# A change to a kernel

A Trainium2 kernel in raw Bass. Each change is traced through the code before it is run; then its result is given, and at the end why.

## The inputs

From the reference program:

~~~python
kernel_name = 'mk_macaron_d1_jaxref_r4_5dcc6d'
~~~

The reference program's inputs, by name, type and shape:

~~~text
L0_attn_x: float32 [2, 2048, 256]
L0_attn_Wq: float32 [256, 256]
L0_attn_bq: float32 [256]
L0_attn_Wk: float32 [256, 256]
L0_attn_bk: float32 [256]
L0_attn_Wv: float32 [256, 256]
L0_attn_bv: float32 [256]
L0_attn_Wo: float32 [256, 256]
L0_attn_bo: float32 [256]
L0_ffn_router_w: float32 [4, 256]
L0_ffn_rn_g: float32 [256]
L0_ffn_rn_b: float32 [256]
L0_ffn_w1: float32 [4, 256, 512]
L0_ffn_ln_g: float32 [4, 512]
L0_ffn_ln_b: float32 [4, 512]
L0_ffn_w2: float32 [4, 512, 256]
L0_ffn_on_g: float32 [256]
L0_ffn_on_b: float32 [256]
~~~

## The kernel

This version passes the check below. Parts that the changes do not touch are left out, as marked.

~~~python
from contextlib import ExitStack
import concourse.bass as bass
from concourse import mybir
ALU = mybir.AluOpType
ACT = mybir.ActivationFunctionType
AX = mybir.AxisListType
F32 = mybir.dt.float32
F16 = mybir.dt.float16
U32 = mybir.dt.uint32
I32 = mybir.dt.int32
RMAX = bass.bass_isa.ReduceOp.max
P = 128
# ... lines 13 to 17 left out
S_SHIFT = 2.0 ** -19
STD_SHIFT = 64.0
ROUND = 2.0 ** 23
def macaron_kernel(nc, x, Wq, bq, Wk, bk, Wv, bv, Wo, bo, router_w, rn_g, rn_b, w1, ln_g, ln_b, w2, on_g, on_b, out):
    NB, T, D = x.shape
    E, _, H = w1.shape
    NT = NB * T // P
    KC = D // P
    HC = H // P
    TB = 4
    BT = TB * P
# ... lines 29 to 35 stand in the diff
    TO = 8
    GO = GT // TO
    S2 = 2 * P
    NJ = GT + E - 1
    NP = 2 * NJ
    REG = GT * P + S2
    AHEAD = 5
    R_HS, R_HT, R_SD, R_Y, R_C = 3, 5, 5, 4, 3
    x_t = x.rearrange("b (n p) d -> p (b n) d", p=P)
    out_t = out.rearrange("b (n p) d -> p (b n) d", p=P)
    slots_in = [nc.dram_tensor(f"slots_in{b}", (E * REG, 2 * D), F16).ap() for b in range(2)]
    w2_kept = nc.dram_tensor("w2_kept", (P, 2 * HC * E * D), F16).ap()
    slots_out = [nc.dram_tensor(f"slots_out{b}", (NJ * S2, D), F32).ap() for b in range(2)]
    with ExitStack() as ctx:
        def sb(name, shape, dt=F32):
# ... lines 51 to 57 stand in the diff
        w2h, w2l = ([w2all[:, part, k] for k in range(HC)] for part in range(2))
        gramh, graml = ([sb(f"gram{part}{c}", [P, E, D], F16) for c in range(KC)] for part in "hl")
        routw = sb("routw", [P, KC, 2 * E], F16)
# ... lines 61 to 63 left out
        identf = sb("identf", [P, P])
        ident16 = sb("ident16", [P, P], F16)
        upper16 = sb("upper16", [P, P], F16)
        ones16 = sb("ones16", [P, P], F16)
# ... lines 68 to 70 left out
        before = sb("before", [P, E, E])
        after = sb("after", [P, E, E])
        jrow = sb("jrow", [P, NJ])
        area = sb("area", [P, 101 * 256])
        def at_kb(kb, shape, dt=F32):
            n = 1
            for k in shape:
                n *= k
            words = n if dt == F32 else n // 2
            assert 256 * kb + words <= 101 * 256
            v = area[:, int(256 * kb):int(256 * kb) + words]
            v = v if dt == F32 else v.bitcast(dt)
            names = "abcdef"[:len(shape)]
            if len(shape) == 1:
                return v
            return v.rearrange(f"p ({' '.join(names)}) -> p {' '.join(names)}", **dict(zip(names, shape)))
# ... lines 87 to 113 left out
        acc1 = at_kb(91, [R_C, D])
        hTa2 = at_kb(94, [2, 2 * KC, P], F16)
# ... lines 116 to 135 stand in the diff
        rngc = sb("rngc", [P, KC])
        rnbc = sb("rnbc", [P, KC])
# ... lines 138 to 153 left out
        epsq, bscale, kappa, aev, iys, gscale = (sc[:, k:k + 1] for k in (0, 1, 2, 4, 5, 7))
        qc, q1, qr, q2, qa, sa = (q[:, k:k + 1] for k in range(6))
        wTh = sb("wTh", [P, 3, KC, D], F16)
        wTl = sb("wTl", [P, 3, KC, D], F16)
        woT = sb("woT", [P, KC, D])
# ... lines 159 to 165 stand in the diff
        xve = sb("xve", [P, GQ, TB])
        xrs = sb("xrs", [P, GQ, TB])
# ... lines 168 to 222 left out
        l_att = sem("l_att")
        l_w1 = [sem(f"l_w1_{e}") for e in range(E)]
        l_x = [sem(f"l_x{k}") for k in range(NBLK)]
# ... lines 226 to 244 left out
        (b_h2, b_U, b_var, b_ve, b_sd, b_s12, b_sdT, b_sdr, b_A, b_Rh, b_Rl, b_O, b_Y) = (
            sem("b_" + n) for n in (
                "h2", "gram_psum", "var", "var_guarded", "stds", "std_parts", "std_T_psum",
                "std_row", "hid_psum", "relu_high", "relu_low", "out_psum", "out_scaled"))
        (c_ya, c_acc, c_mv, c_rs, c_x) = (sem("c_" + n) for n in (
# ... lines 250 to 264 stand in the diff
        m_w2 = sem("w2_kept_and_back")
        dve_done = sem("dve_done")
        pool_done = sem("pool_done")
        block = ctx.enter_context(nc.Block())
        def wait(eng, s, value):
            if value > 0:
                eng.wait_ge(s, value)
# ... lines 272 to 335 left out
        def _(sp):
# ... lines 337 to 340 left out
            for e in range(E):
                sp.dma_start(w128[:, e], w1[e, P:P + 1].to_broadcast([P, H])).then_inc(l_w128, 16)
# ... lines 343 to 348 left out
            for d, v in ((ong, on_g), (onb, on_b)):
                sp.dma_start(d[:, :], v.rearrange("(a n) -> a n", a=1).to_broadcast([P, D])).then_inc(l_on, 16)
            for k in range(GQ, NBLK):
                load_x(k)
            for k, v in enumerate((bq, bk)):
                sp.dma_start(bqk[:, k, :], v.rearrange("(c p) -> p c", p=P),
                             allow_slow_non_contiguous=True).then_inc(l_att, 16)
            for d, v in ((bvB, bv), (boB, bo)):
                sp.dma_start(d[:, :], v.rearrange("(a n) -> a n", a=1).to_broadcast([P, D])).then_inc(l_att, 16)
            def pads(G):
# ... lines 359 to 362 left out
                for e in range(E):
                    row = sp.value_load(padp[0:1, G % 2, e:e + 1], min_val=0, max_val=(E - 1) * REG + GT * P)
                    sp.dma_start(slots_in[G % 2][bass.ds(row, S2), :].rearrange("(s p) d -> p s d", p=P),
                                 zrow[:, :].unsqueeze(1).to_broadcast([P, 2, 2 * D])).then_inc(sc_p[G % 2], 16)
# ... lines 367 to 383 left out
            def store_slots(p, k):
                G, J = group(p)
                S = 2 * p + k
                sp.wait_ge(b_Y, S + 1)
# ... lines 388 to 391 left out
            def mixture(f):
                p0, p1 = f * NP, (f + 1) * NP
                for p in range(p0, p0 + AHEAD):
# ... lines 395 to 402 stand in the diff
                else:
                    sp.wait_ge(m_w2, 16)
# ... lines 405 to 410 left out
                        load_slots(p + AHEAD)
                store_slots(p1 - 1, 0)
# ... lines 413 to 419 stand in the diff
                    sp.dma_start(qx[rows, c % 2, j], qp[rows, :, :, cols]).then_inc(a_qx[c % 2], 16)
            def turn_row(i):
# ... lines 422 to 425 left out
            def attention():
                sp.wait_ge(a_zero, 1)
                expand(0)
                expand(1)
                for c in range(NT):
# ... lines 431 to 437 left out
            for i in range(NT):
                sp.wait_ge(c_x, NT + i + 1)
                sp.dma_start(out_t[:, i, :], X[:, i, :]).then_inc(s_out, 16)
            sp.wait_ge(s_out, 16 * NT)
        @block.gpsimd
        def _(pool):
            step = Steps(pool, pool_done)
            step(pool.memset(identf[:, :], 0.0))
            step(pool.affine_select(out=identf[:, :], in_=identf[:, :], compare_op=ALU.not_equal, fill=1.0,
                                    base=0, pattern=[[-1, P]], channel_multiplier=1))
# ... lines 448 to 459 left out
            pool.tensor_copy(ident16[:, :], identf[:, :])
            step(pool.memset(upper16[:, :], 1.0))
            step(pool.affine_select(out=upper16[:, :], in_=upper16[:, :], compare_op=ALU.is_gt, fill=0.0,
                                    base=0, pattern=[[1, P]], channel_multiplier=-1))
            step(pool.memset(before[:, :, :], 1.0))
            step(pool.affine_select(out=before[:, :, :], in_=before[:, :, :], compare_op=ALU.is_ge, fill=0.0,
                                    base=-1, pattern=[[1, E], [-1, E]], channel_multiplier=0))
            step(pool.tensor_scalar(after[:, :, :], before[:, :, :], -1.0, 1.0, ALU.mult, ALU.add))
            pool.iota(regbase[:, :], pattern=[[REG, E]], base=0, channel_multiplier=0,
                      allow_small_or_imprecise_dtypes=True)
            pool.iota(jrow[:, :], pattern=[[1, NJ]], base=0, channel_multiplier=0,
# ... lines 471 to 478 stand in the diff
                                        base=base, pattern=[[jd, HPC], [0, HD]], channel_multiplier=cm))
# ... lines 480 to 482 left out
            def quad_again(Q):
                pool.wait_ge(r_v2, Q + 1)
                cols = slice(Q % GQ * TB, (Q % GQ + 1) * TB)
                pool.tensor_tensor(r2[:, cols], r2t[:, Q % GQ], nhalf[:, :], ALU.pow).then_inc(r_r2, 1)
# ... lines 487 to 499 left out
            def pair_std(p):
                pool.wait_ge(b_ve, p + 1)
                wait(pool, b_Y, 2 * (p - R_SD + 1))
                pool.tensor_tensor(stds[:, p % R_SD], vare[:, p % 2].unsqueeze(2).to_broadcast([P, 2, 2]),
                                   expo[:, :].unsqueeze(1).to_broadcast([P, 2, 2]), ALU.pow).then_inc(b_sd, 1)
# ... lines 505 to 568 left out
            def gather_last(t):
                if t == 0:
                    for r in range(R_Y):
                        pool.wait_ge(st_y[r], 16 * uses(4 * NP, r, R_Y))
                    pool.wait_ge(r_pos, 4)
                for k, d in enumerate((yA3, yB3)):
# ... lines 575 to 577 left out
            def last_rstd(k):
                pool.wait_ge(c_mv, 3 * GT + k + 1)
                ts = slice(TB * k, TB * (k + 1))
                pool.tensor_tensor(ars3[:, ts], ave3[:, ts], nhalf[:, :], ALU.pow).then_inc(c_rs, 1)
            def clear():
# ... lines 583 to 589 stand in the diff
                f = xf
                me, qe, mo, qo = (ost[:, :, k] for k in (1, 2, 4, 5))
                pool.tensor_tensor(f[:, 0], me, mo, ALU.add)
                pool.tensor_tensor(f[:, 1], me, mo, ALU.subtract)
# ... lines 594 to 603 left out
            def add_bias(n):
                wait(pool, s_h, n + 1)
                xt = X[:, n * TB:(n + 1) * TB, :]
                pool.tensor_tensor(xt, xt, boB[:, :].unsqueeze(1).to_broadcast([P, TB, D]),
                                   ALU.add).then_inc(a_xb, 1)
# ... lines 609 to 641 stand in the diff
                        quad_again(quad_in(c - 3))
# ... lines 643 to 652 left out
        def _(dve):
            step = Steps(dve, dve_done)
            def quad_norm(Q):
# ... lines 656 to 658 left out
                else:
                    dve.wait_ge(a_x, TB * (k + 1))
# ... lines 661 to 677 left out
            def row_low(i):
                dve.wait_ge(r_hh, i + 1)
                dve.tensor_tensor(rows_of(i)[:, 1], h_of(i), rows_of(i)[:, 0], ALU.subtract).then_inc(r_hl, 1)
            def logits(O):
# ... lines 682 to 691 left out
                dve.tensor_tensor(lgd[:, :, :], lgc[:, :, :], lmax[:, :].unsqueeze(2).to_broadcast([P, TO, E]),
                                  ALU.subtract).then_inc(r_lgd, 1)
# ... lines 694 to 1090 left out
            def hT_low(n):
                for c in range(KC):
                    wait(dve, s_hTh, KC * n + (c + 1))
# ... lines 1094 to 1100 stand in the diff
                last.then_inc(p_mx, 1)
            def attention_scales():
# ... lines 1103 to 1114 left out
                dve.tensor_scalar(iys, sc[:, 6:7], qi[:, 5:6], 1.0 / S_SHIFT, ALU.mult, ALU.mult)
                dve.tensor_scalar(bqk[:, :, :], bqk[:, :, :], sa, None, ALU.mult)
                dve.tensor_scalar(bvB[:, :], bvB[:, :], sa, None, ALU.mult).then_inc(p_q, 1)
            def weight_low(k):
                dve.wait_ge(a_wh, k + 1)
                dve.scalar_tensor_tensor(out=wTl[:, k].rearrange("p c n -> p (c n)"), in0=bank[6 + k % 2][:, :],
                                         scalar=qa, in1=wTh[:, k].rearrange("p c n -> p (c n)"),
                                         op0=ALU.mult, op1=ALU.subtract).then_inc(a_wl, 1)
            def query_low(n):
# ... lines 1124 to 1130 stand in the diff
                    rows = slice(2 * j, 2 * j + 2)
                    dve.tensor_tensor(ktok[:, n % 2, 1, rows].rearrange("p t d -> p (t d)"), bank[6 + j][:, :],
                                      ktok[:, n % 2, 0, rows].rearrange("p t d -> p (t d)"),
                                      ALU.subtract).then_inc(a_ktl, 1)
            def values(n):
                wait(dve, a_kt, 2 * n + 2)
                wait(dve, a_kl, n + 1)
                for j in range(2):
                    wait(dve, a_v, 2 * n + (j + 1))
                    dve.scalar_tensor_tensor(out=vf[:, 2 * j:2 * j + 2],
                                             in0=bank[6 + j][:, :].rearrange("p (t d) -> p t d", t=2), scalar=aev,
                                             in1=bvB[:, :].unsqueeze(1).to_broadcast([P, 2, D]),
                                             op0=ALU.mult, op1=ALU.add).then_inc(a_vf, 1)
# ... lines 1144 to 1187 stand in the diff
                        wait(dve, a_wo, c)
                        if octet_in(c, 0) is not None:
                            logits(octet_in(c, 0))
                        if octet_in(c, 2) is not None:
# ... lines 1192 to 1207 stand in the diff
                        token_out(leaving(c - 3))
                    if leaving(c - 1) is not None:
# ... lines 1210 to 1218 left out
                    if c == LOGITS_IN[-1] + 2:
                        tables(2)
# ... lines 1221 to 1226 stand in the diff
            mixture(0)
            attention()
            mixture(1)
        @block.scalar
        def _(act):
# ... lines 1232 to 1236 left out
            act.dma_start(gamB[:, :, :].rearrange("p e n -> p (e n)"),
                          ln_g.rearrange("(a e) n -> a (e n)", a=1).to_broadcast([P, E * H])).then_inc(l_gam, 16)
            def row(i):
# ... lines 1240 to 1243 left out
                act.activation(h_of(i), X[:, i % NT, :], ACT.Identity,
                               bias=xnr[:, b, k:k + 1], scale=xrs[:, b, k:k + 1])
                if i % TO == 0 and G >= 1:
                    act.wait_ge(sc_h[i // TO % GO], 32 * TO * G)
                if i == 2 * GT:
                    act.wait_ge(m_w2, 16)
                    act.wait_ge(b_O, 2 * NP)
                act.activation(rows_of(i)[:, 0], X[:, i % NT, :], ACT.Identity,
                               bias=xnr[:, b, k:k + 1], scale=xrs[:, b, k:k + 1]).then_inc(r_hh, 1)
            def row_T(i):
                act.wait_ge(r_T, turned(i) + 1)
                wait(act, r_L, i - 3)
                act.activation(hTa[:, i % 4].rearrange("p c t -> p (c t)"), token_bank(i)[:, 0:D].bitcast(F16),
                               ACT.Copy).then_inc(r_hT, 1)
# ... lines 1258 to 1261 left out
            def std_row(p):
                act.wait_ge(b_sdT, p + 1)
                act.activation(hT[0:1, p % R_HT, 1::2, :],
                               bank[4][0:1, D:2 * D].bitcast(F16).rearrange("p (k t) -> p k t", k=2),
                               ACT.Copy).then_inc(b_sdr, 1)
# ... lines 1267 to 1271 left out
            def scale_out(p, k):
# ... lines 1273 to 1276 left out
                act.activation(ysb[:, S % R_Y], bank[2 + k][:, 0:D], ACT.Copy,
                               scale=stds[:, p % R_SD, k, 1:2]).then_inc(b_Y, 1)
            def first_weighted(i):
# ... lines 1280 to 1284 left out
                act.activation(acc[:, r], yA[:, r], ACT.Copy,
                               scale=gate[:, G % 2, 0, i % GT:i % GT + 1]).then_inc(c_ya, 1)
# ... lines 1287 to 1296 left out
            def weights():
                def centre(e):
                    act.wait_ge(p_m, e + 1)
                    for c in range(KC):
                        act.activation(w1r[:, e, c, :], w1r[:, e, c, :], ACT.Identity,
                                       bias=nmean[:, e * KC + c:e * KC + c + 1]).then_inc(p_c, 1)
# ... lines 1303 to 1309 left out
                def gram_high(e):
                    act.wait_ge(p_g, e + 1)
                    for c in range(KC):
                        last = act.activation(gramh[c][:, e, :], bank[4 + e % 2][:, c * D:(c + 1) * D], ACT.Copy,
                                              scale=gscale)
# ... lines 1315 to 1396 left out
                if second and j in (16, 17):
                    h_rows(1, range(2 * (j - 16), 2 * (j - 15)))
# ... lines 1399 to 1405 stand in the diff
                    wait(act, s_rs, n + 1)
                    wait(act, s_T, KC * n)
                for t in tiles:
                    last = act.activation(h[:, t, :], X[:, n * TB + t, :], ACT.Identity,
                                          bias=onr[:, t:t + 1], scale=ors[:, t:t + 1])
                if tiles[-1] == TB - 1:
                    last.then_inc(s_h, 1)
            def hT_high(n):
                for c in range(KC):
                    wait(act, s_T, KC * n + (c + 1))
                    if c == 0:
                        wait(act, a_v, 2 * n)
                    act.activation(hTh[:, c, :], bank[6 + c][:, :], ACT.Copy).then_inc(s_hTh, 1)
            def weight_high(k):
                act.wait_ge(a_w, k + 1)
                act.wait_ge(p_q, 3)
                src = bank[6 + k % 2][:, :]
                if k < 3:
                    act.activation(wTh[:, k].rearrange("p c n -> p (c n)"), src, ACT.Copy, scale=qa).then_inc(a_wh, 1)
                else:
                    act.activation(woT[:, :, :].rearrange("p c n -> p (c n)"), src, ACT.Copy).then_inc(a_wh, 1)
            def qk_copy(n, k, dst):
                if k == 1:
# ... lines 1429 to 1441 stand in the diff
            def ktok_high(n):
                for j in range(2):
                    wait(act, a_kt, 2 * n + (j + 1))
                    act.activation(ktok[:, n % 2, 0, 2 * j:2 * j + 2].rearrange("p t d -> p (t d)"),
                                   bank[6 + j][:, :], ACT.Copy).then_inc(a_kth, 1)
# ... lines 1447 to 1467 stand in the diff
                act.wait_ge(c_x, GT)
# ... lines 1469 to 1476 stand in the diff
                    if c > 0:
                        yT_copy(c - 1)
                    if t == 0 and next_block:
                        hT_high(n + 1)
                    if t == 3 and n + 2 < NBLK:
                        h_rows(n + 2, range(2, TB))
# ... lines 1483 to 1490 stand in the diff
                    if leaving(c - 1) is not None:
                        first_weighted(leaving(c - 1))
                    if row_in(c) is not None:
                        row(row_in(c))
# ... lines 1495 to 1504 stand in the diff
                yT_copy(NT - 1)
# ... lines 1506 to 1509 left out
        def _(pe):
# ... lines 1511 to 1530 left out
            def maxima_T(k):
# ... lines 1532 to 1538 left out
                pe.transpose(max_bank(k)[0:4, 0:P], mx[:, k, :], identf[:, :]).then_inc(p_mt, 1)
# ... lines 1540 to 1553 left out
            def router(i):
# ... lines 1555 to 1566 left out
                for c in range(KC):
                    pe.matmul(o, a[:, c], routw[:, c, 0:E], start=(first and c == 0), stop=False, skip_group_check=True)
                    pe.matmul(o, a[:, c], routw[:, c, E:2 * E], start=False, stop=False, skip_group_check=True)
                    last = pe.matmul(o, a[:, KC + c], routw[:, c, 0:E], start=False, stop=(c == KC - 1),
                                     skip_group_check=True)
# ... lines 1572 to 1661 left out
            def layer2(p, s, e):
# ... lines 1663 to 1669 left out
                rows = slice(s * P, (s + 1) * P)
# ... lines 1671 to 1731 left out
            def rows_out_T(n):
                wait(pe, s_h, n + 1)
                wait(pe, a_vf, 2 * n)
# ... lines 1735 to 1738 left out
            def weight_T(k):
                if k == 0:
                    pe.wait_ge(p_q, 3)
                if k >= 2:
                    pe.wait_ge(a_wl, k - 1)
# ... lines 1744 to 1747 left out
                last.then_inc(a_w, 1)
            def split_product(o, lhs, rhs, start, stop, **kw):
                (lh, ll), (rh, rl) = lhs, rhs
                pe.matmul(o, lh, rh, start=start, stop=False, **kw)
                pe.matmul(o, lh, rl, start=False, stop=False, **kw)
                return pe.matmul(o, ll, rh, start=False, stop=stop, **kw)
            def projected(n, k):
                for m in range(KC):
                    if k == 1:
                        wait(pe, s_hTl, KC * n + KC)
                    else:
                        wait(pe, a_qf, 4 * n + (m + 1))
                    cols = slice(m * P, (m + 1) * P)
# ... lines 1761 to 1765 left out
                    last.then_inc(a_qk, 1)
            def keys_T(n):
                wait(pe, a_qf, 4 * n + 4)
                for j in range(2):
                    for t in range(2 * j, 2 * j + 2):
                        for m in range(KC):
                            last = pe.transpose(bank[6 + j][:, (t % 2) * D + m * P:(t % 2) * D + (m + 1) * P],
                                                kf[:, m, t * P:(t + 1) * P], identf[:, :])
                    last.then_inc(a_kt, 1)
            def values(n):
                for j in range(2):
                    wait(pe, a_ktl, 2 * n + (j + 1))
                    for t in range(2 * j, 2 * j + 2):
                        rows = slice(t * P, (t + 1) * P)
                        for c in range(KC):
                            last = split_product(bank[6 + j][:, (t % 2) * D:(t % 2 + 1) * D],
                                                 (hTh[:, c, rows], hTl[:, c, rows]),
# ... lines 1783 to 1840 stand in the diff
                    router(row_in(c + 1 - 3))
                for m in range(KC):
                    last = pe.matmul(bank[5][:, 0:D], yT[:, m, :], woT[:, m, :], start=(m == 0), stop=(m == KC - 1))
                last.then_inc(a_wo, 1)
            def attention():
# ... lines 1846 to 1867 stand in the diff
                        projected(n + 1, 0)
                    if t == 2 and n + 1 < NBLK:
                        values(n + 1)
                    if t == 3 and n + 2 < NBLK:
                        rows_out_T(n + 2)
                y_T(NT - 1)
                project(NT - 1)
# ... lines 1875 to 1898 left out
~~~

## The check

Each version is built for the chip and then run in the instruction-level simulator with its race detector on. The run must end, and the outputs must be finite and agree with the reference within bounds. A version can fail by a data race, a semaphore race, a deadlock, NaN or inf, wrong values, a read of memory that it has not written, or a refusal by the build. The simulator fills memory that was never written with NaN and refuses most reads of bytes that still belong to an earlier tile.

## Change 1, to the kernel above

~~~diff
--- before.py
+++ after.py
@@ -29,7 +29,7 @@
     NBLK = NT // TB
     HD = 16
     HPC = P // HD
-    NG = D // HD // 4
+    CH = P // 2
     NX = 16 * HPC
     GT = 16
     GQ = GT // TB
@@ -51,7 +51,8 @@
             return ctx.enter_context(nc.sbuf_tensor(name, shape, dt))
         def sem(name):
             return ctx.enter_context(nc.semaphore(name))
-        bank = [ctx.enter_context(nc.psum_tensor(f"bank{i}", [P, 512], F32)) for i in range(8)]
+        banks = ctx.enter_context(nc.psum_tensor("banks", [P, 8, 512], F32))
+        bank = [banks[:, i] for i in range(8)]
         X = sb("X", [P, NT, D])
         w1h, w1l = ([[sb(f"w1{part}{c}{m}", [P, E, P], F16) for m in range(HC)] for c in range(KC)] for part in "hl")
         w2all = sb("w2all", [P, 2, HC, E, D], F16)
@@ -116,20 +117,19 @@
         h1 = at_kb(96, [2, D])
         hrow2 = w2all[:, :, :, :, :].rearrange("p a k e d -> p (a k e d)").rearrange("p (t c d) -> p t c d", c=2, d=D)
         wqkv = at_kb(72, [4, KC, D])
-        sm = at_kb(0, [NG, 4, P])
-        shl = at_kb(8, [2, 2, NG, 4, P], F16)
+        sm = at_kb(0, [KC, HPC, CH])
+        shl = at_kb(8, [2, 2, KC, HPC, CH], F16)
+        zst = at_kb(16, [2, 2, KC, P])
         ktok = at_kb(24, [2, 2, TB, D], F16)
         vtok = at_kb(32, [2, 2, TB, D], F16)
         qx = at_kb(40, [2, HPC, KC, 2, P], F16)
-        qf = at_kb(56, [2, KC, BT])
+        qf = [[at_kb(kb, [2 * TB, 2, CH]) for kb in kbs] for kbs in ((56, 60), (4, 20))]
         kf = at_kb(64, [KC, BT])
         vf = at_kb(64, [TB, D])
         qp = at_kb(68, [KC, 2, BT], F16)
         kp = at_kb(72, [2, KC, 2, BT], F16)
-        ysb_a = at_kb(80, [D])
+        ysb_a = at_kb(80, [2, P])
         yT = at_kb(81, [KC, P])
-        dz = at_kb(82, [KC, P])
-        zst = at_kb(83, [2, KC, P])
         rw = sb("rw", [E, D])
         rwT = sb("rwT", [P, KC, E])
         rwg = sb("rwg", [P, KC, E])
@@ -159,7 +159,7 @@
         bqk = sb("bqk", [P, 2, KC])
         bvB = sb("bvB", [P, D])
         boB = sb("boB", [P, D])
-        causal = sb("causal", [P, P])
+        causal = sb("causal", [P, CH])
         sameh = sb("sameh", [P, P])
         xst = sb("xst", [P, GQ, TB, 6])
         xmv = sb("xmv", [P, GQ, TB, 2])
@@ -250,15 +250,13 @@
             "first_weighted", "summed", "stats", "rstd", "x_updated"))
         (s_mv, s_rs, s_h, s_T, s_hTh, s_hTl) = (sem("o_" + n) for n in (
             "stats", "rstd", "rows", "rows_T_psum", "rows_T_high", "rows_T_low"))
-        (a_zero, a_mask, a_w, a_wh, a_wl, a_qk, a_qf, a_qh, a_kh, a_qp, a_kl, a_kt, a_kth, a_ktl, a_v, a_vf,
-         a_vh, a_vl, a_xb, a_s, a_sm, a_sh, a_sl, a_sll, a_y, a_ysb, a_yt, a_ytc, a_wo, a_x, a_dz, a_dzm, a_z) = (
+        (a_zero, a_w, a_wh, a_wl, a_qk, a_qf, a_qh, a_kh, a_qp, a_kl, a_kt, a_kth, a_ktl, a_v, a_vf,
+         a_vh, a_vl, a_xb, a_s, a_sm, a_sh, a_sl, a_y, a_ysb, a_yt, a_ytc, a_wo, a_x, a_dz, a_z) = (
             sem("a_" + n) for n in (
-            "queries_cleared", "state_cleared", "weights_T_psum", "weights_high", "weights_low", "qk_psum", "qk_copied",
+            "queries_cleared", "weights_T_psum", "weights_high", "weights_low", "qk_psum", "qk_copied",
             "q_high", "k_high", "q_parts", "k_parts", "ktok_psum", "ktok_high", "ktok_low", "v_psum",
             "v_copied", "v_high", "v_low", "bias_added", "scores_psum", "scores_masked", "scores_high", "scores_low",
-            "last_scores_low",
-            "y_psum", "y_copied", "yT_psum", "yT_copied", "proj_psum", "x_updated", "kv_psum", "kv_masked",
-            "kv_added"))
+            "y_psum", "y_copied", "yT_psum", "yT_copied", "proj_psum", "x_updated", "kv_psum", "states"))
         a_qx = [sem(f"a_q_expanded{b}") for b in range(2)]
         g_y3 = [sem(f"gathered_last{k}") for k in range(GQ)]
         l_tT = [sem(f"rows_T_{b}") for b in range(2)]
@@ -395,8 +393,13 @@
                     load_slots(p)
                 w2flat = w2all[:, :, :, :, :].rearrange("p a k e d -> p (a k e d)")
                 if f == 0:
-                    for k, w in enumerate((Wq, Wk, Wv, Wo)):
+                    for k, w in enumerate((Wq, Wk, Wv)):
                         sp.dma_start(wqkv[:, k], w.rearrange("(c p) n -> p c n", p=P)).then_inc(l_att, 16)
+                    for c in range(KC):
+                        for r in range(2):
+                            sp.dma_start(wqkv[:, 3, c, r * P:(r + 1) * P].rearrange("p (x d) -> p x d", d=HD),
+                                         Wo[c * P:(c + 1) * P].rearrange("p (x r d) -> r p x d", r=2, d=HD)[r]
+                                         ).then_inc(l_att, 16)
                     sp.wait_ge(p_w2h, HC)
                     sp.wait_ge(p_w2l, HC)
                     sp.dma_start(w2_kept, w2flat).then_inc(m_w2, 16)
@@ -413,7 +416,7 @@
                 store_slots(p1 - 1, 1)
             def expand(c):
                 wait(sp, a_qp, c // TB + 1)
-                wait(sp, a_s, NG * (c - 1))
+                wait(sp, a_s, KC * (c - 1))
                 cols = slice(c % TB * P, (c % TB + 1) * P)
                 for j in range(HPC):
                     rows = slice(j * HD, (j + 1) * HD)
@@ -471,8 +474,10 @@
                       allow_small_or_imprecise_dtypes=True).then_inc(p_k, 1)
             pool.memset(causal[:, :], 1.0)
             step(pool.memset(sameh[:, :], 1.0))
-            step(pool.affine_select(out=causal[:, :], in_=causal[:, :], compare_op=ALU.is_ge, fill=0.0,
-                                    base=0, pattern=[[1, P]], channel_multiplier=-1))
+            for r in range(2):
+                rows = slice(r * CH, (r + 1) * CH)
+                step(pool.affine_select(out=causal[rows, :], in_=causal[rows, :], compare_op=ALU.is_ge, fill=0.0,
+                                        base=0, pattern=[[1, CH]], channel_multiplier=-1))
             sameh_v = sameh[:, :].rearrange("p (j d) -> p j d", d=HD)
             for base, jd, cm in ((0, -HD, 1), (HD - 1, HD, -1)):
                 step(pool.affine_select(out=sameh_v, in_=sameh_v, compare_op=ALU.is_ge, fill=0.0,
@@ -583,7 +588,6 @@
                 pool.wait_ge(p_w1l, KC * HC)
                 pool.wait_ge(r_L, 2 * GT)
                 pool.memset(qx.rearrange("p b a c d t -> p (b a c d t)").bitcast(F32), 0.0).then_inc(a_zero, 1)
-                pool.memset(zst, 0.0).then_inc(a_mask, 1)
             def rs(n):
                 wait(pool, s_mv, n + 1)
                 wait(pool, s_h, n)
@@ -609,33 +613,26 @@
             def key_low(n):
                 wait(pool, a_kh, n + 1)
                 pool.tensor_tensor(kp[:, n % 2, :, 1], kf, kp[:, n % 2, :, 0], ALU.subtract).then_inc(a_kl, 1)
-            def score_low(c, g):
-                wait(pool, a_sh, NG * c + (g + 1))
+            def score_low(c, m):
+                wait(pool, a_sh, KC * c + (m + 1))
                 wait(pool, a_y, c - 1)
-                pool.tensor_tensor(shl[:, c % 2, 1, g], sm[:, g], shl[:, c % 2, 0, g], ALU.subtract).then_inc(a_sl, 1)
-            def add_state(c):
-                b = c // (NT // 2)
-                wait(pool, a_dzm, c + 1)
-                wait(pool, a_y, c + 1)
-                pool.tensor_tensor(zst[:, b], zst[:, b], dz, ALU.add).then_inc(a_z, 1)
+                pool.tensor_tensor(shl[:, c % 2, 1, m], sm[:, m], shl[:, c % 2, 0, m], ALU.subtract).then_inc(a_sl, 1)
             def attention():
-                pool.wait_ge(a_mask, 1)
                 add_bias(0)
                 key_low(0)
-                for g in range(NG - 1):
-                    score_low(0, g)
+                for m in range(KC):
+                    score_low(0, m)
                 for c in range(NT):
                     n, t = c // TB, c % TB
                     if t == 1 and n + 2 < NBLK:
                         rs(n + 2)
-                    for g in range(NG - 1):
+                    for m in range(KC):
                         if c + 1 < NT:
-                            score_low(c + 1, g)
-                        if t == 1 and g == 0 and n + 1 < NBLK:
+                            score_low(c + 1, m)
+                        if t == 1 and m == 0 and n + 1 < NBLK:
                             key_low(n + 1)
                     if t == 0 and n + 1 < NBLK:
                         add_bias(n + 1)
-                    add_state(c)
                     if quad_in(c - 1) is not None:
                         quad_rstd(quad_in(c - 1))
                     if quad_in(c - 3) is not None:
@@ -1094,7 +1091,7 @@
                     dve.tensor_tensor(hTl[:, c, :], bank[6 + c][:, :], hTh[:, c, :],
                                       ALU.subtract).then_inc(s_hTl, 1)
             def attention_maxima():
-                dve.wait_ge(l_att, 16 * 8)
+                dve.wait_ge(l_att, 16 * 11)
                 for j, a in enumerate((wqkv[:, 0:3].rearrange("p k c n -> p (k c n)"),
                                        bqk[:, :, :].rearrange("p k c -> p (k c)"), bvB[:, :])):
                     last = dve.tensor_reduce(mx[:, 3, j:j + 1], a, AX.X, ALU.max, apply_absolute_value=True)
@@ -1124,7 +1121,10 @@
                 wait(dve, a_qh, n + 1)
                 for b in range(2):
                     wait(dve, a_qx[b], NX * 2 * n)
-                dve.tensor_tensor(qp[:, :, 1], qf[:, n % 2], qp[:, :, 0], ALU.subtract).then_inc(a_qp, 1)
+                for c in range(KC):
+                    high, low = (qp[:, c, b].rearrange("p (a t) -> p a t", t=CH) for b in range(2))
+                    last = dve.tensor_tensor(low, qf[n % 2][c][:, :, 0], high, ALU.subtract)
+                last.then_inc(a_qp, 1)
             def ktok_low(n):
                 for j in range(2):
                     wait(dve, a_kth, 2 * n + (j + 1))
@@ -1144,44 +1144,39 @@
             def value_low(n):
                 wait(dve, a_vh, n + 1)
                 dve.tensor_tensor(vtok[:, n % 2, 1], vf, vtok[:, n % 2, 0], ALU.subtract).then_inc(a_vl, 1)
-            def mask_scores(c, g):
-                wait(dve, a_s, NG * c + (g + 1))
-                if g < NG - 1:
-                    wait(dve, a_sl, (NG - 1) * (c - 1) + (g + 1))
-                else:
-                    wait(dve, a_sll, c)
-                dve.scalar_tensor_tensor(out=sm[:, g], in0=bank[g][:, :].rearrange("p (j t) -> p j t", j=4),
-                                         scalar=S_SHIFT, in1=causal[:, :].unsqueeze(1).to_broadcast([P, 4, P]),
+            def mask_scores(c, m):
+                wait(dve, a_s, KC * c + (m + 1))
+                wait(dve, a_sl, KC * (c - 1) + (m + 1))
+                dve.scalar_tensor_tensor(out=sm[:, m], in0=bank[m][:, :].rearrange("p (j t) -> p j t", t=CH),
+                                         scalar=S_SHIFT, in1=causal[:, :].unsqueeze(1).to_broadcast([P, HPC, CH]),
                                          op0=ALU.mult, op1=ALU.mult).then_inc(a_sm, 1)
-            def last_score_low(c):
-                wait(dve, a_sh, NG * c + NG)
-                wait(dve, a_y, c - 1)
-                dve.tensor_tensor(shl[:, c % 2, 1, NG - 1], sm[:, NG - 1], shl[:, c % 2, 0, NG - 1],
-                                  ALU.subtract).then_inc(a_sll, 1)
             def update_x(c):
                 wait(dve, a_wo, c + 1)
                 dve.wait_ge(a_xb, c // TB + 1)
                 dve.tensor_tensor(X[:, c, :], bank[5][:, 0:D], X[:, c, :], ALU.add).then_inc(a_x, 1)
-            def mask_kv(c):
-                wait(dve, a_dz, c + 1)
-                wait(dve, a_z, c)
-                dve.scalar_tensor_tensor(out=dz, in0=bank[5][:, 0:D].rearrange("p (c v) -> p c v", c=KC),
+            def state(c, half):
+                wait(dve, a_y, c - 1)
+                wait(dve, a_dz, 2 * c + half)
+                if half == 0 and c % GT == 0:
+                    dve.memset(zst[:, c % 2, 0], 0.0).then_inc(a_z, 1)
+                    return
+                dve.scalar_tensor_tensor(out=zst[:, c % 2, half], in0=bank[2][:, 0:D].rearrange("p (c v) -> p c v", c=KC),
                                          scalar=S_SHIFT, in1=sameh[:, :].unsqueeze(1).to_broadcast([P, KC, P]),
-                                         op0=ALU.mult, op1=ALU.mult).then_inc(a_dzm, 1)
+                                         op0=ALU.mult, op1=ALU.mult).then_inc(a_z, 1)
             def attention():
                 query_low(0)
                 ktok_low(0)
                 values(0)
                 value_low(0)
-                for g in range(NG):
-                    mask_scores(0, g)
-                last_score_low(0)
+                state(0, 0)
+                state(0, 1)
+                for m in range(KC):
+                    mask_scores(0, m)
                 for c in range(NT):
                     n, t = c // TB, c % TB
                     more, next_block = c + 1 < NT, n + 1 < NBLK
                     if more:
                         mask_scores(c + 1, 0)
-                        mask_scores(c + 1, 1)
                     if t == 0 and next_block:
                         hT_low(n + 1)
                     if c > 0:
@@ -1192,16 +1187,13 @@
                             place(octet_in(c, 2))
                         update_x(c - 1)
                     if more:
-                        mask_scores(c + 1, 2)
-                        mask_scores(c + 1, 3)
+                        mask_scores(c + 1, 1)
+                        state(c + 1, 0)
                     if t == 2 and next_block:
                         query_low(n + 1)
                         ktok_low(n + 1)
                     if t == 3 and next_block:
                         value_low(n + 1)
-                    if more:
-                        last_score_low(c + 1)
-                    mask_kv(c)
                     if t == 0 and n + 2 < NBLK:
                         x_stats(n + 2)
                     if leaving(c - 3) is not None:
@@ -1221,6 +1213,8 @@
                     if c == LOGITS_IN[-1] + 4:
                         positions(2)
                         gates(2)
+                    if more:
+                        state(c + 1, 1)
                     if t == 2 and next_block:
                         values(n + 1)
                 update_x(NT - 1)
@@ -1399,7 +1393,7 @@
             def keys_ahead():
                 for o in range(GO):
                     act.wait_ge(sc_h[o], 32 * TO * 2)
-                qk_copy(0, 1, kf)
+                qk_copy(0, 1, [kf[:, c] for c in range(KC)])
                 key_high(0)
             def h_rows(n, tiles):
                 if tiles[0] == 0:
@@ -1429,13 +1423,18 @@
                     wait(act, a_vl, n)
                 for c in range(KC):
                     wait(act, a_qk, 4 * n + (2 * (1 - k) + c + 1))
-                    act.activation(dst[:, c], bank[6 + c][:, :], ACT.Identity, bias=bqk[:, k, c:c + 1],
-                                   scale=aev).then_inc(a_qf, 1)
+                    src = bank[6 + c][:, :]
+                    if k == 0:
+                        src = src.rearrange("p (a t) -> p a t", t=CH).unsqueeze(2).to_broadcast([P, 2 * TB, 2, CH])
+                    act.activation(dst[c], src, ACT.Identity, bias=bqk[:, k, c:c + 1], scale=aev).then_inc(a_qf, 1)
             def query_high(n):
                 for b in range(2):
                     wait(act, a_qx[b], NX * 2 * n)
                 wait(act, a_qf, 4 * n + 4)
-                act.activation(qp[:, :, 0], qf[:, n % 2], ACT.Copy).then_inc(a_qh, 1)
+                for c in range(KC):
+                    last = act.activation(qp[:, c, 0].rearrange("p (a t) -> p a t", t=CH), qf[n % 2][c][:, :, 0],
+                                          ACT.Copy)
+                last.then_inc(a_qh, 1)
             def key_high(n):
                 wait(act, a_qf, 4 * n + 2)
                 act.activation(kp[:, n % 2, :, 0], kf, ACT.Copy).then_inc(a_kh, 1)
@@ -1447,21 +1446,26 @@
             def value_high(n):
                 wait(act, a_vf, 2 * n + 2)
                 act.activation(vtok[:, n % 2, 0], vf, ACT.Copy).then_inc(a_vh, 1)
-            def score_high(c, g):
-                wait(act, a_sm, NG * c + (g + 1))
+            def score_high(c, m):
+                wait(act, a_sm, KC * c + (m + 1))
                 wait(act, a_y, c - 1)
-                act.activation(shl[:, c % 2, 0, g], sm[:, g], ACT.Copy).then_inc(a_sh, 1)
+                act.activation(shl[:, c % 2, 0, m], sm[:, m], ACT.Copy).then_inc(a_sh, 1)
             def y_copy(c):
                 wait(act, a_y, c + 1)
                 wait(act, a_yt, c)
-                act.activation(ysb_a, bank[4][:, 0:D], ACT.Copy, scale=iys).then_inc(a_ysb, 1)
+                y = banks[:, 3:5, 0:D].rearrange("p a (x r d) -> p a x r d", r=2, d=HD)
+                ys = ysb_a.rearrange("p a (x d) -> p a x d", d=HD)
+                for r in range(2):
+                    rows = slice(r * CH, (r + 1) * CH)
+                    last = act.activation(ys[rows], y[rows, :, :, r], ACT.Copy, scale=iys[rows])
+                last.then_inc(a_ysb, 1)
             def yT_copy(c):
                 wait(act, a_yt, c + 1)
                 wait(act, a_wo, c)
-                act.activation(yT, bank[4][:, 0:D].rearrange("p (c t) -> p c t", c=KC),
-                               ACT.Copy).then_inc(a_ytc, 1)
+                act.activation(yT.rearrange("p r (a t) -> p r a t", a=2),
+                               bank[4][:, 0:D].rearrange("p (a r t) -> p r a t", a=2, r=2), ACT.Copy).then_inc(a_ytc, 1)
             def attention():
-                qk_copy(0, 0, qf[:, 0])
+                qk_copy(0, 0, qf[0])
                 query_high(0)
                 ktok_high(0)
                 value_high(0)
@@ -1469,8 +1473,8 @@
                 act.wait_ge(b_var, 2 * NP)
                 for r in range(R_Y):
                     act.wait_ge(st_y[r], 16 * uses(2 * NP, r, R_Y))
-                for g in range(NG):
-                    score_high(0, g)
+                for m in range(KC):
+                    score_high(0, m)
                 for c in range(NT):
                     n, t = c // TB, c % TB
                     next_block = n + 1 < NBLK
@@ -1483,8 +1487,8 @@
                     if t == 3 and next_block:
                         value_high(n + 1)
                     if c + 1 < NT:
-                        for g in range(NG):
-                            score_high(c + 1, g)
+                        for m in range(KC):
+                            score_high(c + 1, m)
                     if t == 2 and next_block:
                         ktok_high(n + 1)
                     y_copy(c)
@@ -1495,10 +1499,10 @@
                     if octet_in(c, 0) is not None:
                         exps(octet_in(c, 0))
                     if t == 0 and next_block:
-                        qk_copy(n + 1, 1, kf)
+                        qk_copy(n + 1, 1, [kf[:, c] for c in range(KC)])
                         key_high(n + 1)
                     if t == 1 and next_block:
-                        qk_copy(n + 1, 0, qf[:, (n + 1) % 2])
+                        qk_copy(n + 1, 0, qf[(n + 1) % 2])
                         query_high(n + 1)
                     if t == 2 and n + 2 < NBLK:
                         h_rows(n + 2, range(0, 2))
@@ -1783,58 +1787,66 @@
                                                  (wTh[:, 2, c, :], wTl[:, 2, c, :]),
                                                  c == 0, c == KC - 1)
                     last.then_inc(a_v, 1)
-            def scores(c, g):
+            def scores(c, m):
                 n, t = c // TB, c % TB
-                if g == 0:
+                if m == 0:
                     if t == 0:
                         wait(pe, a_kl, n + 1)
                     wait(pe, a_qx[c % 2], NX * (c // 2 + 1))
-                wait(pe, a_sm, NG * (c - 1) + (g + 1))
-                m, j0 = g // 2, 4 * (g % 2)
-                cols = slice(t * P, (t + 1) * P)
-                split_product(bank[g][:, :].rearrange("p (j t) -> p j t", j=4),
-                              (kp[:, n % 2, m, 0, cols], kp[:, n % 2, m, 1, cols]),
-                              (qx[:, c % 2, j0:j0 + 4, m, 0, :], qx[:, c % 2, j0:j0 + 4, m, 1, :]),
-                              True, True).then_inc(a_s, 1)
+                wait(pe, a_sm, KC * (c - 1) + (m + 1))
+                for half in range(2):
+                    rows = slice(half * CH, (half + 1) * CH)
+                    cols = slice(t * P + half * CH, t * P + (half + 1) * CH)
+                    last = split_product(bank[m][rows, :].rearrange("p (j t) -> p j t", t=CH),
+                                         (kp[:, n % 2, m, 0, cols], kp[:, n % 2, m, 1, cols]),
+                                         (qx[:, c % 2, :, m, 0, rows], qx[:, c % 2, :, m, 1, rows]),
+                                         True, True)
+                last.then_inc(a_s, 1)
             def outputs(c):
                 n, t = c // TB, c % TB
-                par, b = n % 2, c // (NT // 2)
-                wait(pe, a_z, c)
+                par = n % 2
+                wait(pe, a_z, 2 * c + 2)
                 wait(pe, a_ytc, c)
-                if c == 0:
-                    pe.wait_ge(a_mask, 1)
-                cols = slice(t * P, (t + 1) * P)
-                for m in range(KC):
-                    pe.matmul(bank[4][:, m * P:(m + 1) * P], qf[:, par, m, cols], zst[:, b, m, :],
-                              start=(m == 0), stop=False, skip_group_check=True)
-                wait(pe, a_sl, (NG - 1) * c + (NG - 1))
-                wait(pe, a_sll, c + 1)
+                for half in range(2):
+                    for m in range(KC):
+                        pe.matmul(bank[3 + half][:, m * P:(m + 1) * P],
+                                  qf[par][m][:, 2 * t + half].rearrange("p a t -> p (a t)"), zst[:, c % 2, half, m, :],
+                                  start=(m == 0), stop=False, skip_group_check=True)
+                wait(pe, a_sl, KC * (c + 1))
                 if t == 0:
                     wait(pe, a_vl, n + 1)
-                for hd in range(4 * NG):
-                    vs = slice(hd * HD, (hd + 1) * HD)
-                    g, j = hd // 4, hd % 4
-                    last = split_product(bank[4][:, vs], (shl[:, c % 2, 0, g, j], shl[:, c % 2, 1, g, j]),
-                                         (vtok[:, par, 0, t, vs], vtok[:, par, 1, t, vs]),
-                                         False, hd == 4 * NG - 1, skip_group_check=True)
+                for hd in range(0, KC * HPC, 2):
+                    m, j = hd // HPC, hd % HPC
+                    vs = slice(hd * HD, (hd + 2) * HD)
+                    for half in range(2):
+                        rows = slice(half * CH, (half + 1) * CH)
+                        last = split_product(bank[3 + half][:, vs],
+                                             (shl[rows, c % 2, 0, m, j:j + 2], shl[rows, c % 2, 1, m, j:j + 2]),
+                                             (vtok[rows, par, 0, t, vs], vtok[rows, par, 1, t, vs]),
+                                             False, hd == KC * HPC - 2, skip_group_check=True)
                 last.then_inc(a_y, 1)
-            def keys_values(c):
+            def keys_values(c, half):
                 t, par = c % TB, c // TB % 2
-                wait(pe, a_x, c)
+                if c == 0 and half == 0:
+                    pe.wait_ge(b_Y, 2 * NP)
+                if t == 0 and half == 0:
+                    wait(pe, a_vl, c // TB + 1)
+                wait(pe, a_z, 2 * c + half + 1)
+                rows = slice(half * CH, (half + 1) * CH)
                 for m in range(KC):
                     cols = slice(m * P, (m + 1) * P)
-                    last = split_product(bank[5][:, cols], (ktok[:, par, 0, t, cols], ktok[:, par, 1, t, cols]),
-                                         (vtok[:, par, 0, t, cols], vtok[:, par, 1, t, cols]),
-                                         True, True)
+                    last = split_product(bank[2][:, cols], (ktok[rows, par, 0, t, cols], ktok[rows, par, 1, t, cols]),
+                                         (vtok[rows, par, 0, t, cols], vtok[rows, par, 1, t, cols]),
+                                         c % GT == 0 and half == 0 and m == 0, True, skip_group_check=True)
                 last.then_inc(a_dz, 1)
             def y_T(c):
                 wait(pe, a_ysb, c + 1)
                 for m in range(KC):
-                    last = pe.transpose(bank[4][:, m * P:(m + 1) * P], ysb_a[:, m * P:(m + 1) * P], identf[:, :])
+                    last = pe.transpose(bank[4][:, m * P:(m + 1) * P], ysb_a[:, m, :], identf[:, :])
                 last.then_inc(a_yt, 1)
             def project(c):
                 wait(pe, a_ytc, c + 1)
-                wait(pe, a_dzm, c + 1)
+                wait(pe, a_x, c)
                 if octet_in(c + 1, 2) is not None:
                     prefix(octet_in(c + 1, 2))
                 if row_in(c + 1 - 3) is not None:
@@ -1846,22 +1858,27 @@
                 projected(0, 0)
                 keys_T(0)
                 values(0)
-                for g in range(NG):
-                    scores(0, g)
+                for m in range(KC):
+                    scores(0, m)
+                keys_values(0, 0)
                 rows_out_T(1)
                 for c in range(NT):
                     n, t = c // TB, c % TB
-                    for g in range(NG):
-                        if c + 1 < NT:
-                            scores(c + 1, g)
-                        if g == 0 and c > 0:
-                            y_T(c - 1)
-                        if g == 1 and c > 0:
-                            project(c - 1)
+                    if c + 1 < NT:
+                        scores(c + 1, 0)
+                    if c > 0:
+                        y_T(c - 1)
+                    if c + 1 < NT:
+                        scores(c + 1, 1)
+                    if c > 0:
+                        project(c - 1)
+                    if c + 1 < NT:
+                        keys_values(c, 1)
                     if t == 2 and n + 1 < NBLK:
                         keys_T(n + 1)
                     outputs(c)
-                    keys_values(c)
+                    if c + 1 < NT:
+                        keys_values(c + 1, 0)
                     if t == 0 and n + 1 < NBLK:
                         projected(n + 1, 1)
                     if t == 1 and n + 1 < NBLK:
~~~

### Trace

1. Hunks in order.
- `NG` goes and `CH = 64` comes.
- The eight PSUM tensors become views of one `banks`.
- The area map changes: `sm`, `shl`, `zst`, `qf`, `ysb_a`; `dz` is gone.
- `causal` becomes [128, 64].
- `a_mask`, `a_sll` and `a_dzm` go.
- Wo loads in four permuted DMAs, and the `l_att` wait becomes 16*11.
- `expand` waits on `KC * (c - 1)`.
- `causal` is built in two partition halves.
- Pool loses `add_state` and the `zst` memset.
- `query_low`, `query_high` and `qk_copy` use doubled queries.
- DVE gains `state(c, half)`.
- `y_copy` and `yT_copy` are re-laid.
- PE scores use banks 0 and 1, the state uses bank 2, outputs use 3 and 4, projection uses 5.

2. Area map, in KB with 256 words each (D=256, KC=2, HPC=8).
- `sm`: 2*8*64 = 1024 words, 0-4. `qf[1][0]`: 8*2*64 = 1024 words, 4-8.
- `shl`: 4096 halves, 8-16. `zst`: 2*2*2*128 words, 16-20. `qf[1][1]`: 20-24.
- `ktok` 24-32, `vtok` 32-40, `qx` 40-56, `qf[0]` 56-64, `kf`/`vf` 64-68, `qp` 68-72, `kp` 72-80, `ysb_a` 80-81, `yT` 81-82.
No two attention buffers overlap, apart from the existing `kf`/`vf` pair. No growth.

3. Wo. The source index is (x r d) with 8*2*16 = 256, and the destination block r holds (x d). `woT[:, r]` then has partition (x d) for heads 2x+r. The count is 4 bias DMAs + 3 weights + 4 Wo pieces = 11, and the wait is `16 * 11`. The permutation must match `yT`, which step 8 tests.

4. Scores. Keys of one half (64 stationary columns) meet the same half's queries, 8*64 = 512 moving columns, into `bank[m][rows, :]`. Start partition 64 is a legal column tile. Does the second `start=True` clear the first half? The Trainium skill's PSUM page limits clearing to the quadrants written, so half 0 survives. `a_s` rises once per m. `mask_scores(c, m)` waits KC*c+m+1, and PE waits `a_sm` KC*(c-1)+m+1 before rewriting. `expand(c)` waits KC*(c-1), which is scores(c-2) complete, the last reader of `qx[c%2]`.
`causal` needs the partition number counted from the start of the slice when rows 64-127 use base 0. The Trainium skill does not say; the per-slice reading gives t >= s in both halves. This remains a small doubt.

5. State recurrence. PE accumulates K^T V in bank 2 across a sequence of GT=16 chunks.
- c=0: `state(0,0)` memsets, a_z=1. `keys_values(0,0)` waits a_z 1 and starts; a_dz=1. `state(0,1)` waits a_dz 1; a_z=2. `keys_values(0,1)` waits a_z 2; a_dz=2. `state(1,0)` waits a_dz 2; a_z=3. `keys_values(1,0)` waits 3.
- c=16: the memset waits a_dz 32, then `keys_values(16,0)` waits a_z 33 and restarts. Only m=0 has start; m=1 finds bits cleared and overwrites.
- c=31: `keys_values(31,0)` runs, `state(31,1)` waits 63, and half 1 is skipped with no reader.
Half 0 and half 1 use row tiles 0 and 64 into one bank, which the PSUM page warns about. Every change of half passes through `wait(pe, a_z, 2 * c + half + 1)`, whose DVE increment waited for the previous `a_dz`. Closed, and DVE reads of bank 2 are ordered by the same pair.
`zst[c%2]` is rewritten after `wait(dve, a_y, c - 1)`, so outputs(c-2) have finished.

6. Deadlock check, middle trip c=7 (n=1, t=3). PE: scores(8,0) needs `a_kl` 3, given by Pool at c=5. Then y_T(6), scores(8,1), project(6), `keys_values(7,1)` needing a_z 16 from DVE trip 6, outputs(7), then `keys_values(8,0)` needing a_vl 3 and a_z 17. DVE trip 7: mask(8,0), update_x(6), mask(8,1), state(8,0) needing a_dz 16 (from `keys_values(7,1)`), value_low(2) giving a_vl 3, and only then state(8,1) needing a_dz 17. `value_low` stands before the wait that depends on it. At t=2, `keys_T` precedes outputs, and DVE `ktok_low` precedes state(c+1,1), while `values` follows it on both engines. No cycle.

7. Outputs. `qf[par][m][:, 2*t+half]` is 64 queries twice, so M=128. `zst` gives [128,128] in bank 3+half with start on m=0 only. Local terms use `shl[rows, ..., j:j+2]`, K=64 and M=2*64, and 32 value columns. Partition half r holds head j+r and only its columns are kept. Row tiles 0 and 64 write banks 3 and 4 respectively, so concurrent tiles never share a bank. The preceding K=128 products are in the full-array mode, while the measured collision is between row tiles of one tiling mode; this closes by that wording only. The three-dimensional stationary operand is contiguous over (j t), step 1 over 128 elements; a builder check on its rank is not visible.

8. `y_copy` reads banks 3 and 4 in one ScalarE instruction; reading several banks in one instruction is allowed on TRN2. `y[rows, :, :, r]` is [64,2,8,16], matching `ys[rows]`. `y_T` puts half a at columns (a r t) of bank 4, and `yT_copy` reorders to (r, a t), so token order is a*64+t and block r meets `woT[:, r]`. This agrees with step 3. PE outputs(c+1) wait `a_ytc` c+1, which follows `y_copy(c)` on ScalarE and so frees both banks.

9. Bank 5. Removing the kv read removes `a_dzm`; project(c) now waits `a_x` c, meaning DVE has read project(c-1) and any logits handled before `update_x(c-1)`. The project start still clears the bank once per chunk, so router columns find clear bits if they live here.

10. First writes over older data. Banks 2 and 3 were read by `scale_out`; `pe.wait_ge(b_Y, 2 * NP)` in `keys_values(0,0)` covers both, since outputs(0) come later. `qf[1]` is first written at c=1 by ScalarE, after its `c_x`, `b_var` and `st_y` waits.
`zst[0,0]` at 16-17 KB: previously these bytes were `shl[1]`, first written after ScalarE's `st_y` wait. Now DVE's memset in `state(0,0)` waits on nothing of its own. The preceding `value_low(0)` has waited `a_vh`, so all earlier ScalarE work and PE work up to `values(0)` is done. A DMA store still reading old staging rows there would not be covered. The old map's lines 87 to 113 are left out, so this is possible but cannot be established.

11. Doubled queries: `qk_copy` broadcasts [P,8,1,64] to [P,8,2,64], and `query_high`/`query_low` read copy 0 only. The WAR on `qf[par]` is ordered, since `a_qk` is produced by PE after outputs of the older block. `key_low` still reads contiguous `kf`.

12. Weighing. No printed line gives a certain fault. The riskiest new accesses are the alternating row tiles in bank 2, closed by the `a_z`/`a_dz` chain, and the unguarded first memset of `zst`, which rests on unseen placement. A race there would be the likeliest failure, followed by a build refusal on an operand form. The forecast is a pass.

Verdict before the run: it passes the check (chance of passing: 68 in 100).

### Result

The version passed the check. It also gave the right result on a Trainium2 chip.

## Why change 1 passed

A near version failed with a data race:

~~~text
PsumBankConflict: PSUM bank conflict (core 0): PE WRITE(bank4) and the earlier PE WRITE(bank4) both use PSUM bank 4, partitions 0-31, and nothing orders them: the earlier instruction is PE instruction #2864 and engine PE is only synchronized with PE instructions through #2810. PSUM collision: two Tensor Engine matmuls from different row tiles (stationary operands at SBUF partitions 0 and 64, tiling mode 64x128) write the same PSUM bank quadrant (partitions 0-127 and 0-127) without ordering. The PE array runs different row tiles of one tiling mode concurrently; on trn2 this is NRT error 1004 (PSUM_COLLISION) at 4 or more fp32 columns per matmul and silently wrong sums at 1-2 columns.
[cut]
~~~

From that version to this one:

~~~diff
--- before.py
+++ after.py
@@ -52,5 +52,6 @@
         def sem(name):
             return ctx.enter_context(nc.semaphore(name))
-        bank = [ctx.enter_context(nc.psum_tensor(f"bank{i}", [P, 512], F32)) for i in range(8)]
+        banks = ctx.enter_context(nc.psum_tensor("banks", [P, 8, 512], F32))
+        bank = [banks[:, i] for i in range(8)]
         X = sb("X", [P, NT, D])
         w1h, w1l = ([[sb(f"w1{part}{c}{m}", [P, E, P], F16) for m in range(HC)] for c in range(KC)] for part in "hl")
@@ -1156,8 +1157,8 @@
             def state(c, half):
                 wait(dve, a_y, c - 1)
+                wait(dve, a_dz, 2 * c + half)
                 if half == 0 and c % GT == 0:
                     dve.memset(zst[:, c % 2, 0], 0.0).then_inc(a_z, 1)
                     return
-                dve.wait_ge(a_dz, 2 * c + half)
                 dve.scalar_tensor_tensor(out=zst[:, c % 2, half], in0=bank[2][:, 0:D].rearrange("p (c v) -> p c v", c=KC),
                                          scalar=S_SHIFT, in1=sameh[:, :].unsqueeze(1).to_broadcast([P, KC, P]),
@@ -1453,9 +1454,9 @@
                 wait(act, a_y, c + 1)
                 wait(act, a_yt, c)
-                y = bank[4][:, :].rearrange("p (x r d) -> p x r d", r=2, d=HD)
-                ys = ysb_a.rearrange("p a (x d) -> p (a x) d", d=HD)
+                y = banks[:, 3:5, 0:D].rearrange("p a (x r d) -> p a x r d", r=2, d=HD)
+                ys = ysb_a.rearrange("p a (x d) -> p a x d", d=HD)
                 for r in range(2):
                     rows = slice(r * CH, (r + 1) * CH)
-                    last = act.activation(ys[rows], y[rows, :, r], ACT.Copy, scale=iys[rows])
+                    last = act.activation(ys[rows], y[rows, :, :, r], ACT.Copy, scale=iys[rows])
                 last.then_inc(a_ysb, 1)
             def yT_copy(c):
@@ -1809,19 +1810,19 @@
                 for half in range(2):
                     for m in range(KC):
-                        pe.matmul(bank[4][:, half * D + m * P:half * D + (m + 1) * P],
+                        pe.matmul(bank[3 + half][:, m * P:(m + 1) * P],
                                   qf[par][m][:, 2 * t + half].rearrange("p a t -> p (a t)"), zst[:, c % 2, half, m, :],
-                                  start=(half == 0 and m == 0), stop=False, skip_group_check=True)
+                                  start=(m == 0), stop=False, skip_group_check=True)
                 wait(pe, a_sl, KC * (c + 1))
                 if t == 0:
                     wait(pe, a_vl, n + 1)
-                for half in range(2):
-                    rows = slice(half * CH, (half + 1) * CH)
-                    for hd in range(0, KC * HPC, 2):
-                        m, j = hd // HPC, hd % HPC
-                        vs = slice(hd * HD, (hd + 2) * HD)
-                        last = split_product(bank[4][:, half * D + hd * HD:half * D + (hd + 2) * HD],
+                for hd in range(0, KC * HPC, 2):
+                    m, j = hd // HPC, hd % HPC
+                    vs = slice(hd * HD, (hd + 2) * HD)
+                    for half in range(2):
+                        rows = slice(half * CH, (half + 1) * CH)
+                        last = split_product(bank[3 + half][:, vs],
                                              (shl[rows, c % 2, 0, m, j:j + 2], shl[rows, c % 2, 1, m, j:j + 2]),
                                              (vtok[rows, par, 0, t, vs], vtok[rows, par, 1, t, vs]),
-                                             False, half == 1 and hd == KC * HPC - 2, skip_group_check=True)
+                                             False, hd == KC * HPC - 2, skip_group_check=True)
                 last.then_inc(a_y, 1)
             def keys_values(c, half):
~~~

The change splits each 128-token chunk into two 64-row halves, so `outputs` issues products whose stationary operands start at SBUF partitions 0 and 64. These are different row tiles. The PSUM and TensorE pages say different row tiles may run together but must not write one bank × quadrant together.

The version holds because `bank[3 + half][:, vs]` gives row tile 0 bank 3 and row tile 64 bank 4, so alternating halves need no wait.

The near version wrote both halves into bank 4 at `half * D + ...`, half 1 directly after half 0. Disjoint columns do not help. Its message names two PE writes to bank 4, row tiles 0 and 64 in mode 64x128, the earlier one being #2864, while PE was synchronized with its own instructions only through #2810. It does not print code lines; the pair is likely the last half-0 and an early half-1 `split_product`. The `banks` tensor and the new `y_copy` view let ScalarE read both banks.

Bank 2 still takes both row tiles. There `wait(pe, a_z, 2 * c + half + 1)` orders each switch, because `state` first waits `a_dz`. The near version skipped that wait on the memset path, so at c=16 no semaphore wait ordered `keys_values(16, 0)` after `keys_values(15, 1)`. That pair is not in the printed message, and that edit alone is not run.

The trace in hindsight. The decision came from step 7 (banks 3 and 4) with step 5 (the `a_z`/`a_dz` chain on bank 2, including a_dz 32 before the c=16 memset). Step 2 is false in "apart from the existing `kf`/`vf` pair": `wqkv` is at 72-80 KB, exactly where `kp` is, as before the change. Step 10's doubt about stores still reading 16-20 KB rested on left-out lines; the race detector reported nothing. Step 4's reading of the partition count in `affine_select` and step 7's doubt about the stationary operand's rank were guesses; both are settled by the right values and the build.

To carry over. When a change splits a TensorE contraction into row tiles, check that different row tiles of one tiling mode write different PSUM banks or quadrants, or that every switch between such row tiles in one bank × quadrant waits for the earlier write's completion, including on early-return paths such as a memset; disjoint columns are not enough.
